# Self-attention, cross-attention and quantized gated feed-forward block over 64 sequences

A Trainium2 kernel in Tile, and a series of changes to it. Each change is traced through the code, then its result is given.

The kernel prepares weights, position biases and four-bit-rounded feed-forward weights once, then handles 64 sequences in 32 groups of two. Each attention unit has three phases, `maxima()`, `exps()` and `output()`: TensorE forms scores in the four `sc` PSUM slots, VectorE and ScalarE turn them into probabilities, and the four `mm` slots serve every other product and transpose. `turns()` feeds self units of one group alternately with cross units of the group before, and the main loop runs `exps()` two turns and `output()` three turns after a unit is fed. From `FIRST_FFN` on, each turn also runs one of the four steps of `ffn`. Results travel from self-attention to cross-attention to `ffn` in the `x1` and `x2` tiles, and tracked reads and writes plus the slot counts of each tag order the engines.

## The inputs

The reference program's inputs, by name, type and shape:

~~~text
x: float32 [64, 128, 256]
ctx_1024: float32 [64, 128, 256]
mask_BxSxS2_ik1: int32 [64, 128, 128]
L0_attn_W_attn: float32 [256, 768]
L0_attn_b_attn: float32 [768]
L0_attn_W_proj: float32 [256, 256]
L0_attn_b_proj: float32 [256]
L0_attn_bias_table: float32 [32, 16]
L0_xattn_Wq: float32 [256, 256]
L0_xattn_Wk: float32 [256, 256]
L0_xattn_Wv: float32 [256, 256]
L0_xattn_Wo: float32 [256, 256]
L0_ffn_w_gate: float32 [704, 256]
L0_ffn_w_up: float32 [704, 256]
L0_ffn_w_down: float32 [256, 704]
~~~

## The kernel

This version passes the check below.

~~~python
import math
from contextlib import ExitStack
import concourse.bass as bass
import concourse.tile as tile
from concourse import mybir
from concourse.masks import make_identity
from concourse._compat import with_exitstack
F32 = mybir.dt.float32
BF16 = mybir.dt.bfloat16
I32 = mybir.dt.int32
AF = mybir.ActivationFunctionType
ALU = mybir.AluOpType
AX = mybir.AxisListType
P = 128
NB, T, C = 64, 128, 256
H, DK = 16, 16
NHG, NHR = 4, 4
NBUCKET = 32
FF = 704
QB = 16
GB = 2
GT = GB * T
NEG = -(2.0**100)
EPS = 1e-5
BELOW_ONE = 1.0 - 2.0**-24
ROUND_C = 1.5 * 2.0**22
EXP_BITS = 0x7F800000
WB = 88
NKD = 6
@with_exitstack
def kernel_body(
    ctx: ExitStack,
    tc: tile.TileContext,
    x, cx, mask, wq1, wk1, wv1, bq1, bk1, bv1, wp1, bp1, table, onehot, flip,
    wq2, wk2, kone, wv2, wo2, w_gate, w_up, w_down, out,
):
    nc = tc.nc
    PSUM = bass.MemoryType.PSUM
    const = ctx.enter_context(tc.tile_pool(name="const", bufs=1))
    ps_mm = ctx.enter_context(tc.tile_pool(name="ps_mm", bufs=4, space=PSUM))
    ps_sc = ctx.enter_context(tc.tile_pool(name="ps_sc", bufs=4, space=PSUM))
    def mm_tile(name):
        return ps_mm.tile([P, 512], F32, tag="mm", name=name)
    ident = const.tile([P, P], F32, name="ident")
    make_identity(nc, ident)
    ident_b = const.tile([P, P], BF16, name="ident_b")
    nc.vector.tensor_copy(ident_b, ident)
    eps_t = const.tile([P, 1], F32, name="eps_t")
    nc.vector.memset(eps_t, EPS)
    def load_w(src, name):
        t = const.tile([P, src.shape[0] // P, src.shape[1]], F32, name=name)
        nc.sync.dma_start(t, src.rearrange("(c p) n -> p c n", p=P))
        return t
    def load_rows(src, name):
        t = const.tile([P, src.shape[1]], F32, name=name)
        nc.sync.dma_start(t, src.to_broadcast([P, src.shape[1]]))
        return t
    def load_flat(src, name):
        t = const.tile(list(src.shape), F32, name=name)
        nc.sync.dma_start(t, src)
        return t
    wk2_sb, wv2_sb = load_w(wk2, "wk2_sb"), load_w(wv2, "wv2_sb")
    wq1_sb, wk1_sb, wv1_sb = load_w(wq1, "wq1_sb"), load_w(wk1, "wk1_sb"), load_w(wv1, "wv1_sb")
    wp1_sb = load_w(wp1, "wp1_sb")
    wq2_sb, wo2_sb = load_w(wq2, "wq2_sb"), load_w(wo2, "wo2_sb")
    bq1_sb, bk1_sb, kone_sb = load_flat(bq1, "bq1_sb"), load_flat(bk1, "bk1_sb"), load_flat(kone, "kone_sb")
    bv1_sb, bp1_sb = load_rows(bv1, "bv1_sb"), load_rows(bp1, "bp1_sb")
    NPAD = 3
    pads = []
    for i in range(NPAD):
        t = const.tile([P, NHG, P], F32, name=f"pad{i}")
        nc.gpsimd.memset(t, 0.0)
        pads.append(t)
    def fp4(pool, dst, src, rows, n, tag, nm):
        nb = n // QB
        amax = pool.tile([P, nb], F32, tag=f"{tag}_amax", name=f"amax_{nm}")[:rows]
        rec = pool.tile([P, nb], F32, tag=f"{tag}_rec", name=f"rec_{nm}")[:rows]
        xn = pool.tile([P, n], F32, tag=f"{tag}_xn", name=f"xn_{nm}")[:rows]
        st = pool.tile([P, n], F32, tag=f"{tag}_st", name=f"st_{nm}")[:rows]
        def blk(ap):
            return ap.rearrange("p (b k) -> p b k", k=QB)
        def bcast(ap):
            return ap.unsqueeze(2).to_broadcast([rows, nb, QB])
        nc.vector.tensor_reduce(amax, blk(src), AX.X, ALU.max, apply_absolute_value=True)
        nc.vector.tensor_scalar(amax, amax, 1.0 / 6.0, 1e-12, ALU.mult, ALU.max)
        nc.vector.reciprocal(rec, amax)
        nc.vector.tensor_tensor(blk(xn), blk(src), bcast(rec), ALU.mult)
        nc.vector.tensor_scalar(xn, xn, BELOW_ONE, None, ALU.mult)
        nc.vector.tensor_scalar(xn.bitcast(I32), xn.bitcast(I32), 1, None, ALU.bitwise_or)
        nc.vector.tensor_scalar(st.bitcast(I32), xn.bitcast(I32), EXP_BITS, None, ALU.bitwise_and)
        nc.vector.tensor_scalar(st, st, 1.0, ROUND_C, ALU.max, ALU.mult)
        nc.vector.tensor_tensor(xn, xn, st, ALU.add)
        nc.gpsimd.tensor_tensor(xn, xn, st, ALU.subtract)
        nc.gpsimd.tensor_tensor(blk(dst), blk(xn), bcast(amax), ALU.mult)
    wgu = const.tile([P, 2, 2, FF], F32, name="wgu")
    wd = const.tile([P, NKD, C], F32, name="wd")
    bias_q = const.tile([P, NHR, NHG, T], F32, name="bias_q")
    bias_k = const.tile([P, NHR, NHG, T], F32, name="bias_k")
    with tc.tile_pool(name="bprep", bufs=1) as bp, tc.tile_pool(
        name="bdram", bufs=1, space=bass.MemoryType.DRAM
    ) as bd:
        tab_sb = bp.tile([NBUCKET + 1, H], F32, name="tab_sb")
        nc.scalar.dma_start(tab_sb, table)
        oh_sb = bp.tile([NBUCKET + 1, 2, 256], F32, name="oh_sb")
        nc.scalar.dma_start(oh_sb, onehot)
        flip_sb = bp.tile([P, P], F32, name="flip_sb")
        nc.scalar.dma_start(flip_sb, flip)
        line = mm_tile("line")
        nc.tensor.matmul(line[:H, :], tab_sb, oh_sb.rearrange("b o j -> b (o j)"), start=True, stop=True)
        line_sb = bp.tile([H, 2, 256], F32, name="line_sb")
        nc.vector.tensor_copy(line_sb.rearrange("h o j -> h (o j)"), line[:H, :])
        line_d = bd.tile([H, 2, 256], F32, name="line_d")
        nc.sync.dma_start(line_d, line_sb)
        for o, dst in ((0, bias_q), (1, bias_k)):
            rev = bp.tile([P, NHR, NHG, T], F32, name=f"rev{o}")
            for r in range(NHR):
                src = bass.AP(
                    tensor=line_d.tensor,
                    offset=line_d.offset + r * 512 + o * 256,
                    ap=[[1, P], [NHR * 512, NHG], [1, T]],
                )
                nc.sync.dma_start(rev[:, r], src)
            for r in range(NHR):
                fp = mm_tile(f"fl{o}{r}")
                nc.tensor.matmul(fp, flip_sb, rev[:, r].rearrange("p g t -> p (g t)"), start=True, stop=True)
                nc.scalar.copy(dst[:, r].rearrange("p g t -> p (g t)"), fp)
    with tc.tile_pool(name="wprep", bufs=1) as wpool:
        for m, src in ((0, w_gate), (1, w_up)):
            wn = wpool.tile([P, 8, C], F32, tag="wn", name=f"wn{m}")
            wf = wn.rearrange("p a k -> p (a k)")
            nc.scalar.dma_start(wn[:WB], src.rearrange("(a p) k -> p a k", p=WB))
            fp4(wpool, wf[:WB], wf[:WB], WB, 8 * C, "w", f"w{m}")
            for a in range(8):
                tp = mm_tile(f"wt{m}{a}")
                for k in range(2):
                    nc.tensor.transpose(tp[:, k * P : k * P + WB], wn[:WB, a, k * P : (k + 1) * P], ident[:WB, :WB])
                nc.scalar.copy(
                    wgu[:, :, m, a * WB : (a + 1) * WB],
                    tp[:, : 2 * P].rearrange("p (k n) -> p k n", k=2)[:, :, :WB],
                )
        wn = wpool.tile([P, 2, FF], F32, tag="wn", name="wnd")
        wf = wn.rearrange("p a k -> p (a k)")
        nc.scalar.dma_start(wn, w_down.rearrange("(a p) k -> p a k", p=P))
        fp4(wpool, wf, wf, P, 2 * FF, "w", "wd")
        for kt in range(NKD):
            kn = min(P, FF - kt * P)
            tp = mm_tile(f"wdt{kt}")
            for a in range(2):
                nc.tensor.transpose(tp[:kn, a * P : (a + 1) * P], wn[:, a, kt * P : kt * P + kn], ident)
            nc.scalar.copy(wd[:kn, kt, :], tp[:kn, :C])
    io = ctx.enter_context(tc.tile_pool(name="io", bufs=2))
    act = ctx.enter_context(tc.tile_pool(name="act", bufs=2))
    qk = ctx.enter_context(tc.tile_pool(name="qk", bufs=3))
    att = ctx.enter_context(tc.tile_pool(name="att", bufs=2))
    ff = ctx.enter_context(tc.tile_pool(name="ff", bufs=2))
    small = ctx.enter_context(tc.tile_pool(name="small", bufs=4))
    n_pad = [0]
    def layernorm(src, nm):
        st = small.tile([P, GB, 6], F32, tag="bn", name=f"bn_{nm}")
        mv = small.tile([P, GB, 2], F32, tag="mv", name=f"mv_{nm}")
        for b in range(GB):
            nc.vector.bn_stats(st[:, b], src[:, b])
            nc.vector.bn_aggr(mv[:, b], st[:, b])
        rs = small.tile([P, GB], F32, tag="rs", name=f"rs_{nm}")
        nc.scalar.activation(rs, mv[:, :, 1], AF.Sqrt, bias=eps_t)
        nc.vector.reciprocal(rs, rs)
        xn = act.tile([P, GB, C], F32, tag="xn", name=f"ln_{nm}")
        for b in range(GB):
            nc.vector.tensor_scalar(
                xn[:, b], src[:, b], mv[:, b, 0:1], rs[:, b : b + 1], ALU.subtract, ALU.mult
            )
        return xn
    def transposed(src, tag, nm):
        dst = act.tile([P, 2, GT], F32, tag=tag, name=f"tr_{nm}")
        for c in range(2):
            tp = mm_tile(f"tp_{nm}_{c}")
            for b in range(GB):
                nc.tensor.transpose(tp[:, b * T : (b + 1) * T], src[:, b, c * P : (c + 1) * P], ident)
            nc.scalar.copy(dst[:, c], tp[:, :GT])
        return dst
    def heads_t(srcT, w, tag, nm, bias=None, scale=None):
        dst = qk.tile([P, NHG, GT], F32, tag=tag, name=f"{tag}_{nm}")
        for g in range(NHG):
            pp = mm_tile(f"pp_{tag}_{nm}_{g}")[:, :GT]
            for c in range(2):
                nc.tensor.matmul(pp, w[:, c, g * P : (g + 1) * P], srcT[:, c], start=(c == 0), stop=(c == 1))
            if bias is None:
                nc.scalar.mul(dst[:, g], pp, scale)
            elif scale is None:
                nc.scalar.activation(dst[:, g], pp, AF.Identity, bias=bias[:, g : g + 1])
            else:
                nc.vector.tensor_scalar(dst[:, g], pp, bias[:, g : g + 1], scale, ALU.add, ALU.mult)
        return dst
    def values(srcT, w, nm, bias=None):
        dst = qk.tile([P, GB, H, DK + 1], F32, tag="v", name=f"v_{nm}")
        nc.gpsimd.memset(dst[:, :, :, DK : DK + 1], 1.0)
        for b in range(GB):
            vp = mm_tile(f"vp_{nm}_{b}")
            for c in range(2):
                nc.tensor.matmul(vp[:, :C], srcT[:, c, b * T : (b + 1) * T], w[:, c], start=(c == 0), stop=(c == 1))
            v3 = vp[:, :C].rearrange("p (h d) -> p h d", d=DK)
            if bias is None:
                nc.scalar.copy(dst[:, b, :, :DK], v3)
            else:
                nc.vector.tensor_tensor(
                    dst[:, b, :, :DK], v3, bias.rearrange("p (h d) -> p h d", d=DK), ALU.add
                )
        return dst
    def scores(lhs, rhs, b, nm, nmask=None, transposed_out=False, rhs_local=False):
        cols = slice(b * T, (b + 1) * T)
        banks = [ps_sc.tile([P, NHG, T], F32, tag="sc", name=f"sc_{nm}_{r}") for r in range(NHR)]
        for g in range(NHG):
            for r in range(NHR):
                rows = slice(32 * r, 32 * r + 32)
                nc.tensor.matmul(
                    banks[r][:, g],
                    lhs[rows, g, cols],
                    rhs[rows, g, :] if rhs_local else rhs[rows, g, cols],
                    start=(nmask is None or g == 0),
                    stop=(nmask is None),
                    skip_group_check=nmask is not None,
                )
        if nmask is not None:
            for r in range(NHR):
                m, i4 = nmask[:, b], ident_b
                l, rr = (m, i4) if transposed_out else (i4, m)
                nc.tensor.matmul(
                    banks[r],
                    l,
                    rr.unsqueeze(1).to_broadcast([P, NHG, T]),
                    start=False,
                    stop=True,
                    skip_group_check=True,
                )
        return banks
    class Attention:
        def __init__(self, b, qT, kT, v, w, resid, dst, nm, nmask=None):
            self.b, self.qT, self.kT, self.v, self.nm, self.nmask = b, qT, kT, v, nm, nmask
            self.w, self.resid, self.dst = w, resid, dst
        def maxima(self):
            self.pad = pads[n_pad[0] % NPAD]
            n_pad[0] += 1
            banks = scores(self.qT, self.kT, self.b, f"{self.nm}a", self.nmask)
            for r in range(NHR):
                src = banks[r]
                if self.nmask is None:
                    src = att.tile([P, NHG, T], F32, tag="sb", name=f"sb_{self.nm}_{r}")
                    nc.vector.tensor_tensor(src, banks[r], bias_q[:, r], ALU.add)
                nc.vector.tensor_reduce(self.pad[:, :, 32 * r : 32 * r + 1], src, AX.X, ALU.max, negate=True)
        def exps(self):
            pt = mm_tile(f"pt_{self.nm}")
            for g in range(NHG):
                nc.tensor.transpose(pt[:, g * T : (g + 1) * T], self.pad[:, g], ident)
            qa = att.tile([P, NHG, T], F32, tag="qa", name=f"qa_{self.nm}")
            nc.vector.tensor_tensor(
                qa,
                pt.rearrange("p (g t) -> p g t", g=NHG),
                self.qT[:, :, self.b * T : (self.b + 1) * T],
                ALU.add,
            )
            banks = scores(self.kT, qa, self.b, f"{self.nm}b", self.nmask, transposed_out=True, rhs_local=True)
            self.pr = att.tile([P, NHR, NHG, T], F32, tag="pr", name=f"pr_{self.nm}")
            for r in range(NHR):
                src = banks[r]
                if self.nmask is None:
                    src = self.pr[:, r]
                    nc.vector.tensor_tensor(src, banks[r], bias_k[:, r], ALU.add)
                nc.scalar.activation(self.pr[:, r], src, AF.Exp)
        def output(self):
            yp = mm_tile(f"yp_{self.nm}")
            y3 = yp[:, : H * (DK + 1)].rearrange("p (h d) -> p h d", d=DK + 1)
            for g in range(NHG):
                for r in range(NHR):
                    h = 4 * g + r
                    nc.tensor.matmul(y3[:, h], self.pr[:, r, g], self.v[:, self.b, h], start=True, stop=True)
            rden = small.tile([P, H], F32, tag="rden", name=f"rden_{self.nm}")
            nc.vector.reciprocal(rden, y3[:, :, DK])
            y = att.tile([P, C], F32, tag="y", name=f"y_{self.nm}")
            nc.vector.tensor_tensor(
                y.rearrange("p (h d) -> p h d", d=DK),
                y3[:, :, :DK],
                rden.unsqueeze(2).to_broadcast([P, H, DK]),
                ALU.mult,
            )
            tp = mm_tile(f"yt_{self.nm}")
            for c in range(2):
                nc.tensor.transpose(tp[:, c * P : (c + 1) * P], y[:, c * P : (c + 1) * P], ident)
            yT = att.tile([P, 2, T], F32, tag="yT", name=f"yT_{self.nm}")
            nc.scalar.copy(yT.rearrange("p c t -> p (c t)"), tp[:, :C])
            po = mm_tile(f"po_{self.nm}")
            for c in range(2):
                nc.tensor.matmul(po[:, :C], yT[:, c], self.w[:, c], start=(c == 0), stop=(c == 1))
            nc.vector.tensor_tensor(self.dst, po[:, :C], self.resid, ALU.add)
    NG = NB // GB
    x1s, x2s = {}, {}
    def self_units(gi):
        bs = slice(gi * GB, (gi + 1) * GB)
        xg = io.tile([P, GB, C], F32, tag="xg", name=f"xg{gi}")
        nc.sync.dma_start(xg, x[bs].rearrange("b t d -> t b d"))
        lnT = transposed(layernorm(xg, f"a{gi}"), "lnT", f"a{gi}")
        qT = heads_t(lnT, wq1_sb, "qT", f"a{gi}", bq1_sb, 1.0 / math.sqrt(DK))
        kT = heads_t(lnT, wk1_sb, "kT", f"a{gi}", bk1_sb)
        v = values(lnT, wv1_sb, f"a{gi}", bv1_sb)
        xb = act.tile([P, GB, C], F32, tag="xb", bufs=3, name=f"xb{gi}")
        nc.gpsimd.tensor_tensor(xb, xg, bp1_sb.unsqueeze(1).to_broadcast([P, GB, C]), ALU.add)
        x1 = x1s[gi] = act.tile([P, GB, C], F32, tag="x1", bufs=3, name=f"x1_{gi}")
        return [Attention(b, qT, kT, v, wp1_sb, xb[:, b], x1[:, b], f"a{gi}_{b}") for b in range(GB)]
    def cross_units(gi):
        bs = slice(gi * GB, (gi + 1) * GB)
        cg = io.tile([P, GB, C], F32, tag="cg", name=f"cg{gi}")
        nc.sync.dma_start(cg, cx[bs].rearrange("b t d -> t b d"))
        mg = io.tile([P, GB, T], I32, tag="mg", name=f"mg{gi}")
        nc.sync.dma_start(mg, mask[bs].rearrange("b t s -> t b s"))
        nm = act.tile([P, GB, T], BF16, tag="nm", name=f"nm{gi}")
        nc.vector.tensor_scalar(nm, mg, 0.0, NEG, ALU.is_equal, ALU.mult)
        cT = transposed(cg, "cT", f"c{gi}")
        kT = heads_t(cT, wk2_sb, "kT", f"c{gi}", kone_sb)
        v = values(cT, wv2_sb, f"c{gi}")
        x1 = x1s.pop(gi)
        lnT = transposed(layernorm(x1, f"c{gi}"), "lnT", f"d{gi}")
        qT = heads_t(lnT, wq2_sb, "qT", f"c{gi}", scale=1.0 / math.sqrt(DK))
        x2 = x2s[gi] = act.tile([P, GB, C], F32, tag="x2", bufs=3, name=f"x2_{gi}")
        return [Attention(b, qT, kT, v, wo2_sb, x1[:, b], x2[:, b], f"c{gi}_{b}", nm) for b in range(GB)]
    def ffn(gi):
        bs = slice(gi * GB, (gi + 1) * GB)
        x2 = x2s.pop(gi)
        ln = layernorm(x2, f"f{gi}")
        lnf = ln.rearrange("p b d -> p (b d)")
        fp4(ff, lnf, lnf, P, GB * C, "q", f"x{gi}")
        yield
        xT = transposed(ln, "fT", f"f{gi}")
        hfs = []
        for b in range(GB):
            cols = slice(b * T, (b + 1) * T)
            hf = ff.tile([P, FF], F32, tag="hf", name=f"hf{gi}_{b}", bufs=3)
            for half in range(2):
                nn = slice(half * (FF // 2), (half + 1) * (FF // 2))
                gp = mm_tile(f"gp{gi}_{b}_{half}")
                up = mm_tile(f"up{gi}_{b}_{half}")
                for m, dst in ((0, gp), (1, up)):
                    for c in range(2):
                        nc.tensor.matmul(
                            dst[:, : FF // 2], xT[:, c, cols], wgu[:, c, m, nn], start=(c == 0), stop=(c == 1)
                        )
                nc.scalar.activation(hf[:, nn], gp[:, : FF // 2], AF.Silu)
                nc.vector.tensor_tensor(hf[:, nn], up[:, : FF // 2], hf[:, nn], ALU.mult)
            hfs.append(hf)
        yield
        for b in range(GB):
            fp4(ff, hfs[b], hfs[b], P, FF, "q", f"h{gi}_{b}")
        yield
        og = io.tile([P, GB, C], F32, tag="og", name=f"og{gi}")
        for b in range(GB):
            hf = hfs[b]
            hT = ff.tile([P, NKD, T], F32, tag="hT", name=f"hT{gi}_{b}")
            for k0, k1 in ((0, 4), (4, NKD)):
                tp = mm_tile(f"ht{gi}_{b}_{k0}")
                for kt in range(k0, k1):
                    kn = min(P, FF - kt * P)
                    nc.tensor.transpose(
                        tp[:kn, (kt - k0) * T : (kt - k0 + 1) * T], hf[:, kt * P : kt * P + kn], ident
                    )
                if k0 == 0:
                    nc.scalar.copy(hT[:, 0:4].rearrange("p k t -> p (k t)"), tp)
                else:
                    nc.scalar.copy(hT[:, 4], tp[:, :T])
                    nc.scalar.copy(hT[:64, 5], tp[:64, T : 2 * T])
            po = mm_tile(f"dp{gi}_{b}")
            for kt in range(NKD):
                kn = min(P, FF - kt * P)
                nc.tensor.matmul(po[:, :C], hT[:kn, kt], wd[:kn, kt], start=(kt == 0), stop=(kt == NKD - 1))
            nc.vector.tensor_tensor(og[:, b], po[:, :C], x2[:, b], ALU.add)
        nc.scalar.dma_start(out[bs].rearrange("b t d -> t b d"), og)
        yield
    def turns():
        for m in range(NG + 1):
            mine = self_units(m) if m < NG else [None] * GB
            theirs = [None] * GB
            for b in range(GB):
                yield mine[b]
                if b == 0 and m >= 1:
                    theirs = cross_units(m - 1)
                yield theirs[b]
        for _ in range(3):
            yield None
    def steps():
        for gi in range(NG):
            for _ in ffn(gi):
                yield gi
    FIRST_FFN = 4 * GB + 2
    assert GB == 2
    line_up = [None] * 3
    feed, ffn_steps = turns(), steps()
    for n in range(2 * GB * (NG + 1) + 3):
        if line_up[-2]:
            line_up[-2].exps()
        if line_up[-3]:
            line_up[-3].output()
        if n >= FIRST_FFN:
            next(ffn_steps)
        unit = next(feed)
        if unit:
            unit.maxima()
        line_up.append(unit)
    for _ in ffn_steps:
        pass
def _buckets():
    import numpy as np
    max_exact = NBUCKET // 2
    hot = np.zeros((NBUCKET + 1, 255), np.float32)
    for j in range(255):
        d = j - 127
        if d < 0:
            hot[NBUCKET, j] = 1.0
            continue
        b = d
        if d >= max_exact:
            b = max_exact + int(math.log(d / max_exact) / math.log(128 / max_exact) * (NBUCKET - max_exact))
        hot[min(b, NBUCKET - 1), j] = 1.0
    both = np.zeros((NBUCKET + 1, 2, 256), np.float32)
    both[:, 0, :255] = hot[:, ::-1]
    both[:, 1, :255] = hot
    return both
def _padded_heads(w):
    import numpy as np
    o = np.zeros(w.shape[:-1] + (NHG, NHR, 32), w.dtype)
    o[..., 1 : 1 + DK] = w.reshape(w.shape[:-1] + (NHG, NHR, DK))
    return o
def _layout(i):
    import numpy as np
    wa, ba = i["L0_attn_W_attn"], i["L0_attn_b_attn"]
    def cols(w):
        return _padded_heads(w).reshape(w.shape[0], NHG * P)
    def rows(b, one=False):
        o = _padded_heads(b)
        if one:
            o[..., 0] = 1.0
        return np.ascontiguousarray(o.reshape(NHG, P).T)
    table = np.full((NBUCKET + 1, H), NEG, np.float32)
    table[:NBUCKET] = i["L0_attn_bias_table"]
    zero = np.zeros((C,), np.float32)
    return {
        "x": i["x"],
        "cx": i["ctx_1024"],
        "mask": i["mask_BxSxS2_ik1"],
        "wq1": cols(wa[:, :C]),
        "wk1": cols(wa[:, C : 2 * C]),
        "wv1": wa[:, 2 * C :],
        "bq1": rows(ba[:C]),
        "bk1": rows(ba[C : 2 * C], one=True),
        "bv1": ba[2 * C :].reshape(1, C),
        "wp1": i["L0_attn_W_proj"],
        "bp1": i["L0_attn_b_proj"].reshape(1, C),
        "table": table,
        "onehot": _buckets(),
        "flip": np.eye(P, dtype=np.float32)[::-1],
        "wq2": cols(i["L0_xattn_Wq"].T),
        "wk2": cols(i["L0_xattn_Wk"].T),
        "kone": rows(zero, one=True),
        "wv2": i["L0_xattn_Wv"].T,
        "wo2": i["L0_xattn_Wo"].T,
        "w_gate": i["L0_ffn_w_gate"],
        "w_up": i["L0_ffn_w_up"],
        "w_down": i["L0_ffn_w_down"],
    }
def kernel(**inputs):
    import numpy as _np
    import concourse.bacc as _bacc
    from concourse.bass_utils import run_bass_kernel_spmd as _run
    nc = _bacc.Bacc("TRN2", target_bir_lowering=False, num_devices=1)
    arrays, args = {}, []
    for name, a in _layout({k: _np.asarray(v) for k, v in inputs.items()}).items():
        a = _np.ascontiguousarray(a)
        arrays[f"in_{name}_dram"] = a
        args.append(nc.dram_tensor(f"in_{name}_dram", a.shape, mybir.dt.from_np(a.dtype), kind="ExternalInput").ap())
    args.append(nc.dram_tensor("out_0_dram", (NB, T, C), F32, kind="ExternalOutput").ap())
    with tile.TileContext(nc) as tc:
        kernel_body(tc, *args)
    r = _run(nc, [arrays], core_ids=[0])
    return r.results[0]["out_0_dram"]
~~~

## The check

Each version is built for the chip and then run in the instruction-level simulator with its race detector on. The run must end, and the outputs must be finite and agree with the reference within bounds. A version can fail by a data race (a PSUM bank conflict among them), a semaphore race, a deadlock, NaN or inf, wrong values, a read of memory that it has not written, or a refusal by the build. The simulator fills memory that was never written with NaN and refuses most reads of bytes that still belong to an earlier tile. Tile gives a tile its slot at its first write; tiles of one tag take their slots in the order in which the code first writes them, while other ready work may be reordered; a deadlock over slots is found when the kernel is built.

## Change 1, to the kernel above

~~~diff
--- before.py
+++ after.py
@@ -181,7 +181,7 @@
     def heads_t(srcT, w, tag, nm, bias=None, scale=None):
         dst = qk.tile([P, NHG, GT], F32, tag=tag, name=f"{tag}_{nm}")
         for g in range(NHG):
-            pp = mm_tile(f"pp_{tag}_{nm}_{g}")[:, :GT]
+            pp = mm_tile(f"pp_{tag}_{nm}_{g}")
             for c in range(2):
                 nc.tensor.matmul(pp, w[:, c, g * P : (g + 1) * P], srcT[:, c], start=(c == 0), stop=(c == 1))
             if bias is None:
~~~

The change drops the `[:, :GT]` slice in `heads_t`, so `pp` is the whole 512-column `mm` tile instead of its first 256 columns. Two things are to be checked: whether the output `pp` of each matmul has the same column count as its moving operand `srcT[:, c]`, and whether each evacuation into `dst[:, g]` reads a `pp` of matching shape whose columns have all been written.

In `heads_t`, `srcT[:, c]` is one plane of a `[P, 2, GT]` tile, and `GT = GB * T` is 2 × 128 = 256. The stationary operand `w[:, c, g * P : (g + 1) * P]` is 128 by 128. The Trainium skill's page "TensorE: Matmul & The Clock Gate" states that a matmul computes `lhsT.T @ rhs`, so the product has 128 rows and one column per moving column, 256 in all. `mm_tile` returns `ps_mm.tile([P, 512], F32, tag="mm", name=name)`, so the unsliced `pp` names 512 columns. One bank holds 512 fp32 values, so the tile itself is legal, but it does not describe this product.

The evacuation is wrong as well. `dst[:, g]` has 256 columns, so `nc.vector.tensor_scalar(dst[:, g], pp, ...)` would take 512 columns into 256, and the matmul supplies values for only 256 of them. That line is reached later: the first call, from `self_units(0)` with `wq1_sb`, issues its matmul for g = 0 and c = 0 first, and the build refuses it there.

Verdict: the build refuses it.

Result: the version was refused by the build.

~~~text
AssertionError: matmul output free dimension mismatch: expected 256 (rhs free dimension), but got 512
  line 401, in kernel_body: unit = next(feed)
  line 377, in turns: mine = self_units(m) if m < NG else [None] * GB
  line 301, in self_units: qT = heads_t(lnT, wq1_sb, "qT", f"a{gi}", bq1_sb, 1.0 / math.sqrt(DK))
  line 186, in heads_t: nc.tensor.matmul(pp, w[:, c, g * P : (g + 1) * P], srcT[:, c], start=(c == 0), stop=(c == 1))
~~~

## Change 2, to the kernel above

~~~diff
--- before.py
+++ after.py
@@ -319,7 +319,7 @@
         x1 = x1s.pop(gi)
         lnT = transposed(layernorm(x1, f"c{gi}"), "lnT", f"d{gi}")
         qT = heads_t(lnT, wq2_sb, "qT", f"c{gi}", scale=1.0 / math.sqrt(DK))
-        x2 = x2s[gi] = act.tile([P, GB, C], F32, tag="x2", bufs=3, name=f"x2_{gi}")
+        x2 = x2s[gi] = act.tile([P, GB, C], F32, tag="x2", name=f"x2_{gi}")
         return [Attention(b, qT, kT, v, wo2_sb, x1[:, b], x2[:, b], f"c{gi}_{b}", nm) for b in range(GB)]
     def ffn(gi):
         bs = slice(gi * GB, (gi + 1) * GB)
~~~

The change removes `bufs=3` from the `x2` tile in `cross_units`, so the tag takes the `act` pool's two slots. Two things are to be checked: whether the last read of `x2` in `ffn(gi)`, the add into `og`, precedes the `output()` that first writes the `x2` of group `gi + 2`, and whether both `output()` calls filling an `x2` precede the `layernorm(x2, ...)` that reads it.

With `n` counted from 0, a unit fed on turn t runs `output()` at n = t + 3. `turns()` feeds group g's cross units on turns 4g + 5 and 4g + 7, so the adds into `self.dst` that fill `x2` stand at 4g + 8 and 4g + 10. `FIRST_FFN` is 10 and `ffn` has four steps, so group g's steps run from 4g + 10 to 4g + 13, and the last holds `nc.vector.tensor_tensor(og[:, b], po[:, :C], x2[:, b], ALU.add)`. Group g + 2 first writes its `x2` at 4g + 16. The last read stands three iterations ahead of the write that wants the slot, so its release depends on nothing behind that write, and two slots are enough.

`layernorm(x2, f"f{gi}")` is in the first step, at 4g + 10. Inside one iteration `line_up[-3].output()` is printed before `next(ffn_steps)`. Both halves, from 4g + 8 and 4g + 10, are therefore written in the code before they are read, and the tracked dependency makes the read wait for them.

Verdict: it passes the check.

Result: the version passed the check.

## Change 3, to the kernel above

~~~diff
--- before.py
+++ after.py
@@ -327,7 +327,7 @@
         ln = layernorm(x2, f"f{gi}")
         lnf = ln.rearrange("p b d -> p (b d)")
         fp4(ff, lnf, lnf, P, GB * C, "q", f"x{gi}")
-        yield
+        yield False
         xT = transposed(ln, "fT", f"f{gi}")
         hfs = []
         for b in range(GB):
@@ -345,10 +345,10 @@
                 nc.scalar.activation(hf[:, nn], gp[:, : FF // 2], AF.Silu)
                 nc.vector.tensor_tensor(hf[:, nn], up[:, : FF // 2], hf[:, nn], ALU.mult)
             hfs.append(hf)
-        yield
+        yield False
         for b in range(GB):
             fp4(ff, hfs[b], hfs[b], P, FF, "q", f"h{gi}_{b}")
-        yield
+        yield False
         og = io.tile([P, GB, C], F32, tag="og", name=f"og{gi}")
         for b in range(GB):
             hf = hfs[b]
@@ -371,39 +371,48 @@
                 nc.tensor.matmul(po[:, :C], hT[:kn, kt], wd[:kn, kt], start=(kt == 0), stop=(kt == NKD - 1))
             nc.vector.tensor_tensor(og[:, b], po[:, :C], x2[:, b], ALU.add)
         nc.scalar.dma_start(out[bs].rearrange("b t d -> t b d"), og)
-        yield
-    def turns():
+        yield True
+    def units():
         for m in range(NG + 1):
             mine = self_units(m) if m < NG else [None] * GB
-            theirs = [None] * GB
+            theirs = None
             for b in range(GB):
-                yield mine[b]
-                if b == 0 and m >= 1:
-                    theirs = cross_units(m - 1)
-                yield theirs[b]
-        for _ in range(3):
-            yield None
-    def steps():
-        for gi in range(NG):
-            for _ in ffn(gi):
-                yield gi
-    FIRST_FFN = 4 * GB + 2
-    assert GB == 2
-    line_up = [None] * 3
-    feed, ffn_steps = turns(), steps()
-    for n in range(2 * GB * (NG + 1) + 3):
-        if line_up[-2]:
-            line_up[-2].exps()
-        if line_up[-3]:
-            line_up[-3].output()
-        if n >= FIRST_FFN:
-            next(ffn_steps)
-        unit = next(feed)
-        if unit:
-            unit.maxima()
-        line_up.append(unit)
-    for _ in ffn_steps:
-        pass
+                if mine[b] is not None:
+                    yield mine[b]
+                if m >= 1:
+                    if theirs is None:
+                        theirs = cross_units(m - 1)
+                    yield theirs[b]
+    AHEAD = 2
+    feed = units()
+    flight = []
+    running = []
+    started = 0
+    n_out = 0
+    done = False
+    while not done or flight or running or started < NG:
+        due = [u for u in flight if u.stage == 2]
+        ready = [u for u in flight if u.stage == 1]
+        if ready and (done or len(ready) >= AHEAD):
+            ready[0].exps()
+            ready[0].stage = 2
+        for u in due:
+            u.output()
+            flight.remove(u)
+            n_out += 1
+        if not running and started in x2s and not any(u.dst.name == x2s[started].name for u in flight):
+            running.append(ffn(started))
+            started += 1
+        if running and next(running[0], True):
+            running.clear()
+        if not done:
+            u = next(feed, None)
+            if u is None:
+                done = True
+            else:
+                u.maxima()
+                u.stage = 1
+                flight.append(u)
 def _buckets():
     import numpy as np
     max_exact = NBUCKET // 2
~~~

The change replaces the fixed turn schedule with a loop over `flight` and `running`, drops the empty turns, and makes `ffn` yield a completion flag. Two things are to be checked: whether every group's `x1`, the first included, is written by both self-attention `output()` calls before `cross_units` runs `layernorm(x1, ...)`, and whether the `u.dst.name` test starts `ffn` only after both halves of its `x2` are written.

Count the loop's iterations from 1. One unit is appended per iteration; `exps()` needs two ready units, so unit k runs it in iteration k + 2 and `output()` in k + 3. Group 0's self units are units 1 and 2, with outputs in iterations 4 and 5. Unit 3 is the first self unit of group 1, and the `next(feed, None)` of iteration 4 calls `cross_units(0)`. By then only `x1[:, 0]` has been written. `layernorm(x1, f"c{gi}")` runs `nc.vector.bn_stats(st[:, b], src[:, b])` for b = 1 on a half whose writer is traced one iteration later, so no dependency can hold the read back. Groups 1 to 30 have a cross unit between their self units, and both outputs precede the call.

The `u.dst.name` test keeps its order: group 0's cross units enter `flight` in iterations 4 and 6 and leave in 7 and 9, so one is always present until both halves of `x2` are written. The early read of `x1` in group 0 takes unwritten memory, and `layernorm` would normalize whatever bytes lie there.

Verdict: it reads memory that it has not written, or goes out of bounds.

Result: the version read memory that it had not written, or went out of bounds.

~~~text
RuntimeError: Attempt to read data for sbuf tensor x1_0_392 (id: 60) accessed memory that's uninitialized
~~~

## Change 4, to the kernel above

~~~diff
--- before.py
+++ after.py
@@ -301,9 +301,9 @@
         qT = heads_t(lnT, wq1_sb, "qT", f"a{gi}", bq1_sb, 1.0 / math.sqrt(DK))
         kT = heads_t(lnT, wk1_sb, "kT", f"a{gi}", bk1_sb)
         v = values(lnT, wv1_sb, f"a{gi}", bv1_sb)
-        xb = act.tile([P, GB, C], F32, tag="xb", bufs=3, name=f"xb{gi}")
+        xb = act.tile([P, GB, C], F32, tag="xb", name=f"xb{gi}")
         nc.gpsimd.tensor_tensor(xb, xg, bp1_sb.unsqueeze(1).to_broadcast([P, GB, C]), ALU.add)
-        x1 = x1s[gi] = act.tile([P, GB, C], F32, tag="x1", bufs=3, name=f"x1_{gi}")
+        x1 = x1s[gi] = act.tile([P, GB, C], F32, tag="x1", name=f"x1_{gi}")
         return [Attention(b, qT, kT, v, wp1_sb, xb[:, b], x1[:, b], f"a{gi}_{b}") for b in range(GB)]
     def cross_units(gi):
         bs = slice(gi * GB, (gi + 1) * GB)
~~~

The change removes `bufs=3` from the `xb` and `x1` tiles in `self_units`, leaving each tag the `act` pool's two slots. Two things are to be checked: whether the last cross-attention `output()` reading `x1` as `resid` precedes the first write of the `x1` two groups later, and whether the last self-attention `output()` reading `xb` precedes the `nc.gpsimd.tensor_tensor` that writes the `xb` two groups later.

With `n` counted from 0, `turns()` feeds group g's self units on turns 4g and 4g + 2 and its cross units on 4g + 5 and 4g + 7; each `output()` follows three iterations later. `x1` of group g takes its slot at 4g + 3, when the first self `output()` adds into `self.dst`. Its readers are the `layernorm` at 4g + 5 and the cross outputs, which take it as `self.resid` at 4g + 8 and 4g + 10. Group g + 2 first writes its `x1` at 4(g + 2) + 3 = 4g + 11. The last read stands one iteration earlier in the code, so two slots suffice and the wait points backwards.

`xb` of group g is written by `nc.gpsimd.tensor_tensor` inside `self_units(g)`, in the `next(feed)` of iteration 4g. The two self outputs read it as `resid` at 4g + 3 and 4g + 5. The `xb` of group g + 2 is written at 4g + 8, three iterations after the last of those reads, so its slot is released by code that stands ahead of it.

Verdict: it passes the check.

Result: the version passed the check.

## Change 5, to the kernel above

~~~diff
--- before.py
+++ after.py
@@ -149,10 +149,10 @@
                 nc.tensor.transpose(tp[:kn, a * P : (a + 1) * P], wn[:, a, kt * P : kt * P + kn], ident)
             nc.scalar.copy(wd[:kn, kt, :], tp[:kn, :C])
     io = ctx.enter_context(tc.tile_pool(name="io", bufs=2))
-    act = ctx.enter_context(tc.tile_pool(name="act", bufs=2))
-    qk = ctx.enter_context(tc.tile_pool(name="qk", bufs=3))
+    act = ctx.enter_context(tc.tile_pool(name="act", bufs=1))
+    qk = ctx.enter_context(tc.tile_pool(name="qk", bufs=2))
     att = ctx.enter_context(tc.tile_pool(name="att", bufs=2))
-    ff = ctx.enter_context(tc.tile_pool(name="ff", bufs=2))
+    ff = ctx.enter_context(tc.tile_pool(name="ff", bufs=1))
     small = ctx.enter_context(tc.tile_pool(name="small", bufs=4))
     n_pad = [0]
     def layernorm(src, nm):
~~~

The change lowers the default `bufs` of pools `act` and `ff` from two to one and of `qk` from three to two. Two things are to be checked: whether each new `v` tile in `values` can get one of two slots without blocking the `output()` that last reads the old one, and whether no other `layernorm` writes the single `xn` slot between `ffn`'s first step and `transposed(ln, ...)`.

With `n` counted from 0, `self_units(m)` writes its `v` at 4m and `cross_units(m - 1)` at 4m + 1, so with two slots, in the steady state, each new `v` replaces the last one of its kind. The old self `v` is last read by the `yp` matmuls at 4m + 1, the old cross `v` by those at 4m + 2. While the new `v` waits, its two `vp` tiles hold two of four `mm` slots. Before the self `yp` comes one `pt`; before the cross `yp` come two `tp`, four `pp` and one `pt`. They drain into `lnT`, `qT` and `qa`, none of which needs the new `v`; the single `lnT` slot is freed by the self `vp` matmuls. So ready work passes through the other two slots, `yp` is computed, and the old `v` is released.

`ffn` writes `xn` at 4g + 10 and transposes it at 4g + 11. The other `layernorm` calls fall on turns 4m and 4m + 1. Turn 4g + 10 yields `mine[1]` or None, and `exps()` and `output()` call no `layernorm`, so the slot stays with `ffn`. The old `qT`, `kT` and `nm` of each kind are last read by the `exps()` at the head of the iteration that writes the new ones, and the other lowered tags are used up in the call or step that writes them.

Verdict: it passes the check.

Result: the version passed the check.

## Change 6, on top of change 4

~~~diff
--- before.py
+++ after.py
@@ -319,7 +319,7 @@
         x1 = x1s.pop(gi)
         lnT = transposed(layernorm(x1, f"c{gi}"), "lnT", f"d{gi}")
         qT = heads_t(lnT, wq2_sb, "qT", f"c{gi}", scale=1.0 / math.sqrt(DK))
-        x2 = x2s[gi] = act.tile([P, GB, C], F32, tag="x2", bufs=3, name=f"x2_{gi}")
+        x2 = x2s[gi] = act.tile([P, GB, C], F32, tag="x2", name=f"x2_{gi}")
         return [Attention(b, qT, kT, v, wo2_sb, x1[:, b], x2[:, b], f"c{gi}_{b}", nm) for b in range(GB)]
     def ffn(gi):
         bs = slice(gi * GB, (gi + 1) * GB)
@@ -371,39 +371,50 @@
                 nc.tensor.matmul(po[:, :C], hT[:kn, kt], wd[:kn, kt], start=(kt == 0), stop=(kt == NKD - 1))
             nc.vector.tensor_tensor(og[:, b], po[:, :C], x2[:, b], ALU.add)
         nc.scalar.dma_start(out[bs].rearrange("b t d -> t b d"), og)
-        yield
-    def turns():
+    def units():
         for m in range(NG + 1):
             mine = self_units(m) if m < NG else [None] * GB
-            theirs = [None] * GB
+            theirs = None
             for b in range(GB):
-                yield mine[b]
-                if b == 0 and m >= 1:
-                    theirs = cross_units(m - 1)
-                yield theirs[b]
-        for _ in range(3):
-            yield None
-    def steps():
-        for gi in range(NG):
-            for _ in ffn(gi):
-                yield gi
-    FIRST_FFN = 4 * GB + 2
-    assert GB == 2
-    line_up = [None] * 3
-    feed, ffn_steps = turns(), steps()
-    for n in range(2 * GB * (NG + 1) + 3):
-        if line_up[-2]:
-            line_up[-2].exps()
-        if line_up[-3]:
-            line_up[-3].output()
-        if n >= FIRST_FFN:
-            next(ffn_steps)
-        unit = next(feed)
-        if unit:
-            unit.maxima()
-        line_up.append(unit)
-    for _ in ffn_steps:
-        pass
+                if mine[b] is not None:
+                    yield mine[b]
+                if m >= 1:
+                    if theirs is None:
+                        theirs = cross_units(m - 1)
+                    yield theirs[b]
+    AHEAD = 2
+    feed = units()
+    flight = []
+    running = []
+    started = 0
+    n_out = 0
+    done = False
+    while not done or flight or running or started < NG:
+        due = [u for u in flight if u.stage == 2]
+        ready = [u for u in flight if u.stage == 1]
+        if ready and (done or len(ready) >= AHEAD):
+            ready[0].exps()
+            ready[0].stage = 2
+        for u in due:
+            u.output()
+            flight.remove(u)
+            n_out += 1
+        if running:
+            for f in list(running):
+                if next(f, True) is True:
+                    running.remove(f)
+        else:
+            if started < NG and started in x2s and not any(u.dst.name == x2s[started].name for u in flight):
+                running.append(ffn(started))
+                started += 1
+        if not done:
+            u = next(feed, None)
+            if u is None:
+                done = True
+            else:
+                u.maxima()
+                u.stage = 1
+                flight.append(u)
 def _buckets():
     import numpy as np
     max_exact = NBUCKET // 2
~~~

The change gives `x2` the pool's two slots and replaces the fixed turn schedule with a loop over `flight` and `running`. Two things are to be checked: whether both self-attention `output()` calls write `x1` before `cross_units` calls `layernorm(x1, ...)` for every group, the first included, and whether `ffn` advances fast enough that each new `x2` finds one of its two slots released.

Count iterations from 1: unit k is appended in iteration k and runs `output()` in k + 3. Group 0's self outputs stand in 4 and 5, yet `cross_units(0)` runs in 4, so its `layernorm` reads an unwritten half of `x1`. Only a run meets that fault; slots are settled earlier, at the build.

Group g's cross outputs stand in 4g + 7 and 4g + 9. `ffn(0)` is appended in 9, and each group costs five iterations, one `else` and four `next` calls, so the add into `og` stands in 5g + 13. For group 6 that is 43, but group 8 first writes `x2` in 39, while groups 6 and 7 hold both slots.

By 43 the four `mm` slots hold `po` tiles: cross group 8 (39 and 41), self group 10 (42), cross group 9 (43). The cross ones wait for `x2`. Group 10's waits for `x1`, held by groups 8 and 9; group 8's is still `resid` for the blocked add of 41. So `ffn(6)` gets no `tp`, its add never runs, and group 6's `x2` stays held.

Verdict: it deadlocks.

Result: the version deadlocked.

~~~text
DeadlockException: Deadlock detected!
Tile x2_8_5801 (needed by I-6159, InstTensorTensor from kernel.py::293) is waiting for a slot of tag 'x2' of pool 'act' (bufs=2); all of that tag's slots are held by x2_6_4519, x2_7_5154.
Tile nm11_7686 (needed by I-7687, InstTensorScalarPtr from kernel.py::315) is waiting for a slot of tag 'nm' of pool 'act' (bufs=2); all of that tag's slots are held by nm10_7009, nm9_6359.
Tile mg13_8966 (needed by I-8967, InstDMACopy from kernel.py::313) is waiting for a slot of tag 'mg' of pool 'io' (bufs=2); all of that tag's slots are held by mg11_7684, mg12_8319.
Tile xb12_7539 (needed by I-7540, InstTensorTensor from kernel.py::305) is waiting for a slot of tag 'xb' of pool 'act' (bufs=2); all of that tag's slots are held by xb10_6227, xb11_6904.
[cut]
~~~
